# A change to a kernel

A Trainium2 kernel in raw Bass. Each change is traced through the code before it is run; then its result is given, and at the end why.

## The inputs

From the reference program:

~~~python
kernel_name = 'mk_seq_preln_d1_jaxref_r4_c6da50'
_drawn_inputs = setup_inputs
def setup_inputs(seed: int=0):
    np.random.seed(seed)
    _w = jnp.asarray
    def _L0_attn_setup():
        import jax, jax.numpy as jnp
        import numpy as np
        B, T, D = (4, 1024, 256)
        HD = 64
        H = D // HD
        C = 64
        key = jax.random.key(seed)
        k1, k2, k3 = jax.random.split(key, 3)
        out = jax.random.normal(k1, (B, T, D), jnp.float32)
        W_write = jax.random.normal(k2, (D, D), jnp.float32) * 0.03
        W_read = jax.random.normal(k3, (D, D), jnp.float32) * 0.03
        decay = jnp.full((H,), 4.6, jnp.float32)
        log_alpha = jnp.log(jnp.full((H,), 0.03, jnp.float32))
        return {'out': out, 'W_write': W_write, 'W_read': W_read, 'decay': decay, 'log_alpha': log_alpha}
    _L0_attn_in = _L0_attn_setup()
    def _L0_ffn_setup():
        import jax, jax.numpy as jnp
        import numpy as np
        NUM_EXPERTS = 8
        TOP_K = 2
        key = jax.random.key(seed)
        ks = jax.random.split(key, 6)
        B, S, D, F = (2, 512, 256, 1024)
        E = NUM_EXPERTS
        sd = 1.0 / np.sqrt(D)
        sf = 1.0 / np.sqrt(F)
        return {'x': jax.random.normal(ks[0], (B, S, D), dtype=jnp.float32), 'gate_w': jax.random.normal(ks[1], (E, D), dtype=jnp.float32) * sd, 'w1': jax.random.uniform(ks[2], (F, E, D), dtype=jnp.float32, minval=-sd, maxval=sd), 'b1': jax.random.uniform(ks[3], (E, F), dtype=jnp.float32, minval=-sd, maxval=sd), 'w2': jax.random.uniform(ks[4], (D, E, F), dtype=jnp.float32, minval=-sf, maxval=sf), 'b2': jax.random.uniform(ks[5], (E, D), dtype=jnp.float32, minval=-sf, maxval=sf)}
    _L0_ffn_in = _L0_ffn_setup()
    _d = {'L0_attn_out': _L0_attn_in['out'], 'L0_attn_W_write': _L0_attn_in['W_write'], 'L0_attn_W_read': _L0_attn_in['W_read'], 'L0_attn_decay': _L0_attn_in['decay'], 'L0_attn_log_alpha': _L0_attn_in['log_alpha'], 'L0_ffn_gate_w': _L0_ffn_in['gate_w'], 'L0_ffn_w1': _L0_ffn_in['w1'], 'L0_ffn_b1': _L0_ffn_in['b1'], 'L0_ffn_w2': _L0_ffn_in['w2'], 'L0_ffn_b2': _L0_ffn_in['b2']}
    _x0 = _d['L0_attn_out']
    _d['L0_attn_out'] = jax.random.normal(jax.random.fold_in(jax.random.key(seed), 1), (2, 2048, 256), dtype=_x0.dtype)
    del _x0
    return _d
def setup_inputs(seed=0):
    import zlib
    import numpy as np
    out = dict(_drawn_inputs(seed))
    spreads = {'L0_attn_decay': (4.599999904632568, 0.2), 'L0_attn_log_alpha': (-3.5065579414367676, 0.2)}
    factors = {'L0_ffn_b1': 8.0, 'L0_ffn_b2': 8.0}
    for name, (base, spread) in spreads.items():
        noise = np.random.default_rng([zlib.crc32(name.encode()), seed]).standard_normal(out[name].shape)
        drawn = base * np.exp(spread * noise) if base else spread * noise
        out[name] = jnp.asarray(drawn.astype(out[name].dtype))
    for name, factor in factors.items():
        out[name] = (out[name] * factor).astype(out[name].dtype)
    return out
~~~

## The kernel

This version passes the check below. Parts that the changes do not touch are left out, as marked.

~~~python
from contextlib import ExitStack
import numpy as np
import concourse.bass as bass
from concourse import mybir
F32 = mybir.dt.float32
F16 = mybir.dt.float16
BF16 = mybir.dt.bfloat16
I32 = mybir.dt.int32
U32 = mybir.dt.uint32
ALU = mybir.AluOpType
ACT = mybir.ActivationFunctionType
AX = mybir.AxisListType
P = 128
B, T, D = 2, 2048, 256
H, HD = 4, 64
E, F = 8, 1024
KD = D // P
MF = F // P
NCH = T // P
TOK = B * T
EPS = 1e-5
TILE = 256
# ... lines 23 to 29 left out
ROW = D + E + 1
WSCALE = 64.0
PIECE = 1024
NPIECE = E * 4
# ... lines 34 to 40 stand in the diff
assert sum(PIECES) == NPIECE
# ... lines 42 to 44 left out
LATE = NCH - 2
# ... lines 46 to 64 left out
def constants():
# ... lines 66 to 83 left out
    put("step", np.arange(TOK // TILE)[None, :] * TILE)
    put("upto", (np.arange(E)[None, :] <= np.arange(E)[:, None]).reshape(1, -1))
# ... lines 86 to 92 stand in the diff
        def sem(name):
            return ctx.enter_context(nc.semaphore(name))
# ... lines 95 to 102 left out
        ident = const_of("ident")
        before = const_of("before")
        before16 = sb("before16", [P, P], BF16)
# ... lines 106 to 113 stand in the diff
        decayM = sb("decayM", [P, 2, KD, P])
# ... lines 115 to 117 left out
        b1T = sb("b1T", [P, E, MF])
# ... lines 119 to 139 left out
        arena = sb("arena", [P, ARENA])
        at = [0]
        def carve(words):
            a = at[0]
            at[0] += words
            assert at[0] <= ARENA, at[0]
            return arena[:, a:a + words]
        xt = carve(2 * 2 * D).rearrange("p (s b d) -> p s b d", s=2, b=2)
        xn = carve(2 * 2 * D).rearrange("p (s b d) -> p s b d", s=2, b=2)
        xnT = carve(2 * 2 * KD * (P + 1)).bitcast(F16).rearrange("p (h s b k t) -> p h s b k t", h=2, s=2, b=2, k=KD)
# ... lines 150 to 152 left out
        scores = carve(2 * H * P).rearrange("p (b s k t) -> p b s k t", b=2, s=2, k=KD)
        state = carve(B * KD * HD).rearrange("p (b k i) -> p b k i", b=2, k=KD)
# ... lines 155 to 165 stand in the diff
        tile_rows = carve(2 * 4 * TILE // 2).rearrange("p (s w) -> p s w", s=2)
        turned = carve(2 * 2 * KD * TILE // 2).bitcast(F16).rearrange("p (s h k t) -> p s h k t", s=2, h=2, k=KD)
# ... lines 168 to 176 left out
        def small(w, dt=F32):
            a = small_at[0]
            small_at[0] += w
            v = tiny[:, a:a + w]
            return v if dt == F32 else v.bitcast(dt)
        by_batch = lambda v: v.rearrange("p (b e) -> p b e", b=B)
        stats1 = by_batch(small(B * 6))
        moments1 = by_batch(small(B * 2))
        rs1, shift1, gain1 = ([small(B) for _ in range(2)] for _ in range(3))
# ... lines 186 to 192 stand in the diff
        shifted = by_batch(small(B * E))
        masked = by_batch(small(B * E))
# ... lines 195 to 202 left out
        late_shifted = sb("late_shifted", [P, 2 * B * E])
# ... lines 204 to 206 left out
        mask_of = lambda m: mask[:] if m < LATE else late_mask[:, m - LATE]
# ... lines 208 to 230 stand in the diff
        x_in = [sem(f"x_in{s}") for s in range(2)]
        third_in = sem("third_in")
        decay_masked = sem("decay_masked")
        casts_done = sem("casts_done")
        first_gain = sem("first_gain")
        w_in = [sem(f"w_in{s}") for s in range(4)]
        row_out = [sem(f"row_out{s}") for s in range(ROWS)]
        x1_out = [sem(f"x1_out{s}") for s in range(2)]
        zrow_out = sem("zrow_out")
        S = {n: sem(n) for n in (
            "stats1_done", "moments1_done", "ve1_done", "rs1_done", "shift1_done", "gain1_done", "xn_done", "xT_ps", "xT_done", "xcol_done", "xlo_done",
# ... lines 242 to 248 stand in the diff
        wide_done = sem("wide_done")
        half_done = sem("half_done")
        table_step = sem("table_step")
        pad_out = sem("pad_out")
        padrow_done = sem("padrow_done")
        pad_sent = sem("pad_sent")
        b2_in = [sem(f"b2_in{s}") for s in range(2)]
        tile_ld = [sem(f"tile_ld{s}") for s in range(4)]
        rows_ld = [sem(f"rows_ld{s}") for s in range(2)]
        S2 = {n: sem(n) for n in ("gate_done", "turned_done", "thi_done", "tlo_done", "prep_done", "h_ps", "act_done", "hhi_done", "hhi_act_done", "split_done", "l2_done", "ylow_done", "ybias_done",
                                  "yout_done", "last_ps")}
        added = sem("added")
        block = ctx.enter_context(nc.Block())
        def active(n, lag):
            return 0 <= n - lag < NCH
        def reached(eng, name, n):
            if n >= 0:
                eng.wait_ge(S[name], n + 1)
# ... lines 267 to 282 left out
        def res_of(n):
            a = (n % 4) * (B * D)
            return res[:, a:a + B * D].rearrange("p (b d) -> p b d", b=B)
# ... lines 286 to 307 left out
        def _(sp):
            def load_x(n, par):
                reached(sp, "res_done", n - 2)
                reached(sp, "xn_done", n - 2)
                sp.dma_start(xt[:, par], both(x_rows, n)).then_inc(x_in[par], 16)
# ... lines 313 to 323 stand in the diff
                sp.dma_start(weights[:, o:o + PIECE], experts[j]).then_inc(w_in[j % 4], 16)
            def step(n):
                par = n % 2
# ... lines 327 to 331 left out
                if n == 3:
                    sp.wait_ge(setup_pool, 3)
# ... lines 334 to 392 left out
        def _(pool):
# ... lines 394 to 416 left out
            def casts():
# ... lines 418 to 421 left out
                for c in range(2):
                    a0 = CONST["padtoken"][0] + c
                    pool.tensor_copy(pad[:, c, ROW - 1:ROW].bitcast(I32), consts[:, a0:a0 + 1]).then_inc(casts_done, 1)
                pool.tensor_copy(padrow_i[:], const_of("padrow")).then_inc(padrow_done, 1)
            def step(n):
                par = n % 2
                if n == 2:
                    first_residual(0)
# ... lines 430 to 449 stand in the diff
                        for k in range(2):
                            at_bk = slot_i[:, m % ROWS, 2 * b + k:2 * b + k + 1]
                            pool.indirect_dma_start(
                                out=sent, out_offset=bass.IndirectOffsetOnAxis(ap=at_bk, axis=0),
                                in_=row[:, m % ROWS, b, :], in_offset=None).then_inc(row_out[m % ROWS], 16)
# ... lines 455 to 463 left out
                            in_=pad[:, c, :], in_offset=None).then_inc(pad_sent, 16)
# ... lines 465 to 472 stand in the diff
                if i > 0:
                    pool.wait_ge(added, 16 * UNIT[i])
                for u in units(i):
                    came(pool, "ybias_done", u)
                    at_u = tile_in[:, u % 8, E:E + 1].bitcast(I32)
                    pool.indirect_dma_start(
# ... lines 479 to 487 stand in the diff
        def _(a):
            for src, dst in ((decay, gam), (log_alpha, alphas)):
                a.dma_start(dst[:, 0:H], src.rearrange("(a h) -> a h", a=1).to_broadcast([P, H])).then_inc(decay_in, 16)
            a.wait_ge(decay_in, 32)
            a.activation(gam[:], gam[:], ACT.Exp, scale=-1.0).then_inc(setup_act, 1)
# ... lines 493 to 496 left out
            a.activation(decayK[:], lng[:, 0:H], ACT.Exp, scale=const_of("left")).then_inc(setup_act, 1)
            def fades():
# ... lines 499 to 502 left out
                a.activation(decayC[:], lng[:, H:H + KD], ACT.Exp, scale=float(P)).then_inc(setup_act, 1)
# ... lines 504 to 508 left out
            def split_high(j):
                a.wait_ge(w_in[j % 4], 16 * (j // 4 + 1))
# ... lines 511 to 521 stand in the diff
                n = rows_of(i)
                a.activation(turned[:, i % 2, 0, :, 0:n].rearrange("p k (g t) -> p k g t", t=SQ),
                             tileT[:, 0:KD * n].rearrange("p (g k t) -> p k g t", k=KD, t=SQ),
# ... lines 525 to 534 stand in the diff
                reached(a, "shift2_done", m)
                if m < 2:
# ... lines 537 to 543 stand in the diff
                s = m % 2
                reached(a, "xn_done", m)
                reached(a, "state_ps", m - 2)
                for h in range(H):
                    d = slice(h * HD, (h + 1) * HD)
                    last = a.activation(keys[:, s, :, d], xn[:, s, :, d], ACT.Copy,
                                        scale=decayK[:, h:h + 1])
# ... lines 551 to 566 left out
            def reads_high(m):
# ... lines 568 to 572 left out
                a.activation(readsT[:, 1 - s, :, :, 0:1].rearrange("p b k t -> p (b k) t"),
                             ps_read[:, :, :, P - 1:P].rearrange("p b k t -> p (b k) t"),
                             ACT.Copy).then_inc(S["read_done"], 1)
            def chunk_high(m):
                s = m % 2
# ... lines 578 to 583 stand in the diff
                if m < NCH:
# ... lines 585 to 591 left out
                a.activation(xnT[:, 0, s, :, :, P:P + 1].rearrange("p b k t -> p (b k) t"), src,
                             ACT.Copy).then_inc(S["xcol_done"], 1)
# ... lines 594 to 603 left out
            def step(n):
                if 1 < n:
                    last_column(n - 1)
                if active(n, 1):
                    chunk_high(n - 1)
                for j in splits(n)[0:1]:
# ... lines 610 to 625 stand in the diff
                    chunk_normalise(n)
                if active(n, 3):
                    normalise(n - 3)
                if n == NCH:
                    last_column(NCH)
# ... lines 631 to 648 stand in the diff
# ... lines 649 to 674 left out
            def gated_bias(i):
# ... lines 676 to 678 left out
                for u in units(i):
                    a.activation(yout[:, u % 4], b2_cur[:, i % 2], ACT.Copy,
                                 scale=gate_cur[:, u % 8:u % 8 + 1]).then_inc(S2["yout_done"], 1)
            def high_half(g):
                came(a, "act_done", g)
                came(a, "l2_done", g - 4)
                a.activation(h_hi[:, g % 4], act[:, g % 2], ACT.Copy).then_inc(S2["hhi_act_done"], 1)
            last_step()
            gelu(2)
# ... lines 688 to 694 stand in the diff
# ... lines 695 to 705 left out
# ... lines 706 to 711 stand in the diff
                                       in0=weights[:, (j + AHEAD) * PIECE:(j + AHEAD + 1) * PIECE], scalar=WSCALE,
                                       in1=halves[:, j * 2 * PIECE:j * 2 * PIECE + PIECE], op0=ALU.mult,
                                       op1=ALU.subtract).then_inc(S["wlo_done"], 1)
# ... lines 715 to 720 left out
            def largest(m):
                reached(v, "logit_done", m)
                for b in range(B):
                    last = v.max(top[:, b], logit[:, b])
                last.then_inc(S["top_done"], 1)
                reached(v, "top_done", m)
                v.tensor_tensor(shifted_of(m), logit, top[:, :, 0:1].to_broadcast([P, B, E]),
                                ALU.subtract).then_inc(S["shifted_done"], 1)
                for b in range(B):
                    last = v.max_index(top_at[:, b], top[:, b], logit[:, b])
                last.then_inc(S["top_at_done"], 1)
            def choose(m):
                reached(v, "top_at_done", m)
                v.tensor_tensor(pick[:], const_of("experts").unsqueeze(1).unsqueeze(1).to_broadcast([P, B, 2, E]),
                                top_at[:, :, 0:2].unsqueeze(3).to_broadcast([P, B, 2, E]),
                                ALU.is_equal).then_inc(S["pick_done"], 1)
                reached(v, "pick_done", m)
                reached(v, "rank_ps", m - 1)
                v.tensor_tensor(mask_of(m), pick[:, :, 0], pick[:, :, 1], ALU.add).then_inc(S["mask_done"], 1)
            def weigh_gates(m):
                reached(v, "exp_done", m)
                v.tensor_reduce(esum, shifted, AX.X, ALU.add).then_inc(S["esum_done"], 1)
                reached(v, "mask_done", m)
                v.tensor_tensor(masked, shifted, mask[:], ALU.mult).then_inc(S["masked_done"], 1)
            def late_place(m):
                reached(v, "rank_ps", m)
                reached(v, "base_done", m - 1)
                v.tensor_tensor(slots, ps_rank, base[:].unsqueeze(1).to_broadcast([P, B, E]),
                                ALU.add).then_inc(S["slots_done"], 1)
                scattered(v, m - ROWS)
                v.tensor_copy(row[:, m % ROWS, :, ROW - 1].bitcast(I32),
                              token_i[:, 2 * m:2 * m + 2]).then_inc(S["token_done"], 1)
                reached(v, "slots_done", m)
                v.tensor_tensor(base[:], ps_total, base[:], ALU.add).then_inc(S["base_done"], 1)
                v.tensor_tensor(picked[:], pick[:], slots.unsqueeze(2).to_broadcast([P, B, 2, E]),
                                ALU.mult).then_inc(S["picked_done"], 1)
                reached(v, "picked_done", m)
                with nc.allow_low_precision(reason="whole numbers below 2**24"):
                    v.tensor_reduce(slot_i[:, m % ROWS], picked[:].rearrange("p b k e -> p (b k) e"), AX.X,
                                    ALU.add).then_inc(S["slot_i_done"], 1)
# ... lines 761 to 777 left out
            def place(m):
                reached(v, "rank_ps", m)
                reached(v, "base_done", m - 1)
                if m == 0:
                    v.wait_ge(casts_done, 2)
                v.tensor_tensor(slots, ps_rank, base[:].unsqueeze(1).to_broadcast([P, B, E]),
                                ALU.add).then_inc(S["slots_done"], 1)
                reached(v, "esum_done", m)
                v.reciprocal(rsum, esum).then_inc(S["rsum_done"], 1)
                reached(v, "slots_done", m)
                v.tensor_tensor(base[:], ps_total, base[:], ALU.add).then_inc(S["base_done"], 1)
                v.tensor_tensor(picked[:], pick[:], slots.unsqueeze(2).to_broadcast([P, B, 2, E]),
                                ALU.mult).then_inc(S["picked_done"], 1)
                reached(v, "rsum_done", m)
                reached(v, "masked_done", m)
                scattered(v, m - ROWS)
                v.tensor_tensor(row[:, m % ROWS, :, D:D + E], masked, rsum.unsqueeze(2).to_broadcast([P, B, E]),
                                ALU.mult).then_inc(S["gates_done"], 1)
                v.tensor_copy(row[:, m % ROWS, :, ROW - 1].bitcast(I32),
                              token_i[:, 2 * m:2 * m + 2]).then_inc(S["token_done"], 1)
                reached(v, "picked_done", m)
                with nc.allow_low_precision(reason="whole numbers below 2**24"):
                    v.tensor_reduce(slot_i[:, m % ROWS], picked[:].rearrange("p b k e -> p (b k) e"), AX.X,
                                    ALU.add).then_inc(S["slot_i_done"], 1)
            def residual(m):
                reached(v, "proj_ps", m)
                reached(v, "res_done", m)
                v.tensor_tensor(res_of(m), ps_proj, res_of(m), ALU.add).then_inc(S["x1_done"], 1)
# ... lines 806 to 811 left out
            def residual_moments(m):
                reached(v, "stats2_done", m)
                reached(v, "ve2_done", m - 1)
                for b in range(B):
# ... lines 816 to 824 stand in the diff
# ... lines 825 to 831 left out
# ... lines 832 to 837 stand in the diff
                                                  in1=ps_state[:, :, k], op0=ALU.mult, op1=ALU.add)
                last.then_inc(S["state_done"], 1)
# ... lines 840 to 860 left out
            def chunk_queries(m):
# ... lines 862 to 868 left out
                last.then_inc(S["queries_done"], 1)
            def step(n):
                if n == NCH:
# ... lines 872 to 905 stand in the diff
                    split_low(j)
            def last_step():
# ... lines 908 to 929 stand in the diff
# ... lines 930 to 1057 left out
                        last = v.scalar_tensor_tensor(out=gate_cur[:, u % 8:u % 8 + 1], in0=const_of("place")[:, 0:1],
                                                      scalar=t_shift[:, n:n + 1], in1=own, op0=ALU.is_ge, op1=ALU.mult)
# ... lines 1060 to 1123 left out
            def projections_high():
                v.wait_ge(proj_in, 16)
                v.tensor_scalar(ww16[:, 0], ww_words, WSCALE, None, ALU.mult).then_inc(setup_dve, 1)
            def projections_low():
# ... lines 1128 to 1133 stand in the diff
            chunk_stats(1)
# ... lines 1135 to 1141 left out
            projections_high()
# ... lines 1143 to 1171 stand in the diff
                if g == NG + 2:
                    finish_last()
                elif g - 3 == GROUP[i + 1] - 1:
# ... lines 1175 to 1186 stand in the diff
                    low_tile(STARTS[g + 3])
# ... lines 1188 to 1220 left out
        def _(pe):
            three = [(k, x, w) for k in range(KD) for x, w in HIGH_LOW]
# ... lines 1223 to 1261 stand in the diff
                pe.matmul(ps_rank[:, 1], ones16[:], mask_of(m)[:, 0], start=False, stop=True, skip_group_check=True)
                pe.matmul(ps_total, ones16[:], mask_of(m)[:, 0], start=True, stop=False)
                pe.matmul(ps_total, ones16[:], mask_of(m)[:, 1], start=False, stop=True).then_inc(S["rank_ps"], 1)
# ... lines 1265 to 1320 left out
            def states(m):
# ... lines 1322 to 1327 stand in the diff
                        d, cols = slice(h % 2 * HD, (h % 2 + 1) * HD), slice(h * HD, (h + 1) * HD)
                        last = pe.matmul(ps_state[d, b, h // 2], keys[:, s, b, cols], vals[:, b, cols],
# ... lines 1330 to 1351 stand in the diff
            keep_warm(86)
            pe.wait_ge(const_in, 16)
            turn_chunk(0)
# ... lines 1355 to 1372 stand in the diff
                both_halves = halves[:, bass.ds(e * EW + (2 * (2 + m // 4) * PIECE + m % 4 * D), 2 * PIECE)]
# ... lines 1374 to 1382 left out
            def pair(f, z):
# ... lines 1384 to 1398 left out
                for r in range(4):
# ... lines 1400 to 1408 left out
                    if z is not None:
# ... lines 1410 to 1416 left out
                        at = slice(mm * cols + c * P, mm * cols + (c + 1) * P)
# ... lines 1418 to 1423 left out
            def last_groups():
                t = NT - 1
                for z, c in ((NG - 3, 0), (NG - 2, 0), (NG - 3, 1), (NG - 1, 0), (NG - 2, 1), (NG - 1, 1)):
                    came(pe, "split_done", z)
                    to = ps_y[(UNIT[t] + c) % 4]
                    for mm in range(2):
                        m = mm + 2 * (z - GROUP[t])
                        at = slice(mm * TILE + c * P, mm * TILE + (c + 1) * P)
# ... lines 1432 to 1435 left out
                    if z == NG - 1:
                        last.then_inc(S2["last_ps"], 1)
# ... lines 1438 to 1455 stand in the diff
                    if i + 1 == NE:
# ... lines 1457 to 1460 left out
def kernel(L0_attn_out, L0_attn_W_write, L0_attn_W_read, L0_attn_decay, L0_attn_log_alpha,
# ... lines 1462 to 1464 left out
    blocks = lambda w: np.ascontiguousarray(w.reshape(KD, P, -1).transpose(1, 0, 2))
# ... lines 1466 to 1469 left out
    arrays = {
# ... lines 1471 to 1476 stand in the diff
        "experts": np.ascontiguousarray(np.concatenate([w1, w2], axis=1).reshape(NPIECE, P, PIECE)),
# ... lines 1478 to 1488 left out
~~~

## The check

Each version is built for the chip and then run in the instruction-level simulator with its race detector on. The run must end, and the outputs must be finite and agree with the reference within bounds. A version can fail by a data race, a semaphore race, a deadlock, NaN or inf, wrong values, a read of memory that it has not written, or a refusal by the build. The simulator fills memory that was never written with NaN and refuses most reads of bytes that still belong to an earlier tile. The race detector takes semaphore waits and drains, with what follows from them, as order. Queue order serves between TensorE's matmuls and transposes, except in the row-tile case below; on another engine it does not order a compute instruction's write after an earlier compute instruction's read, whatever the distance. It also counts as data races, when nothing orders them, two engines on one PSUM bank and 32-partition quadrant, reads included; two matmuls from different row tiles of one tiling mode into one bank and quadrant; and two Pool instructions in which different Q7 cores both read or both write the same 16 partitions, the cores being counted from each operand's start partition. A wait on an engine's compute instruction covers its earlier compute instructions. Most reads of SBUF or PSUM bytes last written under another tensor's name are refused, padding included.

## Change 1, to the kernel above

~~~diff
--- before.py
+++ after.py
@@ -34,7 +34,7 @@
 EW = 4 * 2 * PIECE
 HIGH_LOW = ((0, 0), (0, 1), (1, 0))
 AHEAD = 2
-LAG = 5
+LAG = 4
 ROWS = 4
 PACED = 5
 PIECES = (0, 0, 1, 3, 3, 3, 3, 3, 2, 2, 2, 2, 2, 2, 2, 2)
@@ -86,7 +86,7 @@
     put("half", np.arange(TOK // HALF)[None, :] * HALF)
     put("tile", np.arange(NX)[None, :])
     return c
-def build(nc, x, w_write, w_read, decay, log_alpha, gate_w, experts, b1, b2, const, out):
+def build(nc, x, w_write, w_read, w_read_rows, decay, log_alpha, gate_w, experts, b1, b2, const, out):
     with ExitStack() as ctx:
         def sb(name, shape, dt=F32):
             return ctx.enter_context(nc.sbuf_tensor(name, shape, dt))
@@ -106,8 +106,14 @@
         ones16 = sb("ones16", [P, P], BF16)
         ww16 = sb("ww16", [P, 2, KD * D], F16)
         wwT16 = ww16[:].rearrange("p h (k d) -> p h k d", k=KD)
-        wrT = sb("wrT", [P, KD, D])
+        wrT = sb("wrT", [P, KD, D + E])
         gateT = sb("gateT", [P, KD, E])
+        gate16 = sb("gate16", [P, 2, KD, E], F16)
+        gate_x_part = sb("gate_x_part", [P, B, E])
+        sides = sb("sides", [P, 4, B])
+        roots = sb("roots", [P, B])
+        rs2_slots = sb("rs2_slots", [P, 2, B])
+        rs2_of = lambda m: rs2_slots[:, m % 2]
         gam = sb("gam", [P, H])
         lng = sb("lng", [P, H + KD])
         alphas = sb("alphas", [P, H + KD])
@@ -155,11 +161,12 @@
         end_early = at[0]
         res = carve(4 * 2 * D)
         readsT = carve(2 * 2 * KD * (P + 1)).rearrange("p (s b k t) -> p s b k t", s=2, b=2, k=KD)
-        xmT = carve(2 * D).rearrange("p (b k t) -> p b k t", b=2, k=KD)
         row_words = carve(ROWS * 2 * ROW)
         row = row_words.rearrange("p (s b w) -> p s b w", s=ROWS, b=2)
         ww_words = row_words[:, 0:KD * D]
         third_x = row_words[:, 4 * ROW:4 * ROW + 2 * D].rearrange("p (b d) -> p b d", b=2)
+        minus_mean = row_words[:, 2 * ROW:2 * ROW + P]
+        wr_rows = row_words[:, 6 * ROW:6 * ROW + KD * D].rearrange("p (j i) -> p j i", j=KD)
         x_of = lambda m: third_x if m == 2 else xt[:, m % 2]
         end_one = at[0]
         at[0] = 0
@@ -186,7 +193,7 @@
         ve1 = small(B)
         stats2 = by_batch(small(B * 6))
         moments2 = by_batch(small(B * 2))
-        ve2, rs2, shift2 = small(B), small(B), small(B)
+        ve2, shift2 = small(B), small(B)
         logit = by_batch(small(B * E))
         top = by_batch(small(B * 8))
         top_at = by_batch(small(B * 8, U32))
@@ -208,23 +215,35 @@
         shifted_of = lambda m: shifted if m < LATE else by_batch(late_shifted[:, (m - LATE) * B * E:(m - LATE + 1) * B * E])
         psum = ctx.enter_context(nc.psum_tensor("psum", [P, 8, 512], F32))
         ps_xT = psum[:, 0, :].rearrange("p (b k t) -> p b k t", b=2, k=KD)
-        ps_xT_of = lambda m: ps_xT if m != 1 else ps_mT
-        ps_mT = psum[:, 1, :].rearrange("p (b k t) -> p b k t", b=2, k=KD)
+        ps_xT_of = lambda m: ps_xT if m != 1 else ps_xT_one
+        ps_xT_one = psum[:, 7, :].rearrange("p (b k t) -> p b k t", b=2, k=KD)
         ps_rank = psum[:, 7, 0:B * E].rearrange("p (b e) -> p b e", b=B)
         ps_total = psum[:, 7, B * E:B * E + E]
-        ps_logit = psum[:, 1, 0:B * E].rearrange("p (b e) -> p b e", b=B)
+        ps_gate_mean = psum[:, 6, 0:E]
+        ps_wr_gate = psum[:, 6, 0:KD * E].rearrange("p (k e) -> p k e", k=KD)
         ps_val = psum[:, 2, :].rearrange("p (b d) -> p b d", b=2)
         ps_score = psum[:, 3:5, :].rearrange("p s (b w) -> p s b w", b=2)
         ps_read = psum[:, 5, :].rearrange("p (b k t) -> p b k t", b=2, k=KD)
-        ps_state = psum[:, 6, 0:B * KD * HD].rearrange("p (b k i) -> p b k i", b=2, k=KD)
-        ps_proj = psum[:, 7, :].rearrange("p (b d) -> p b d", b=2)
+        ps_state = psum[:, 1, 0:B * KD * HD].rearrange("p (b k i) -> p b k i", b=2, k=KD)
+        ps_gate_x = psum[:, 1, B * KD * HD:B * KD * HD + B * E].rearrange("p (b e) -> p b e", b=B)
+        ps_both = psum[:, 6:8, 0:D + E]
+        ps_proj = ps_both[:, :, 0:D]
+        ps_gate_read = ps_both[:, :, D:D + E]
         ps_h = psum[:, 3:5, :]
-        ps_y = [psum[:, bank, :].rearrange("p (l d) -> p l d", l=2) for bank in (0, 2, 5, 6)]
+        ps_y = [psum[:, bank, :].rearrange("p (l d) -> p l d", l=2) for bank in (0, 2, 5, 1)]
         const_in = sem("const_in")
         decay_in = sem("decay_in")
         proj_in = sem("proj_in")
         read_in = sem("read_in")
         gate_in = sem("gate_in")
+        b1_in = sem("b1_in")
+        rows_in = sem("rows_in")
+        mean_set = sem("mean_set")
+        gate_mean_ps = sem("gate_mean_ps")
+        gate_centred = sem("gate_centred")
+        gate_halves = sem("gate_halves")
+        wr_gate_ps = sem("wr_gate_ps")
+        wr_gate_done = sem("wr_gate_done")
         setup_act = sem("setup_act")
         setup_dve = sem("setup_dve")
         setup_pool = sem("setup_pool")
@@ -242,7 +261,7 @@
             "res_done", "keys_done", "queries_done", "val_ps", "val_done", "score_ps", "score_done",
             "read_ps", "read_done", "state_ps", "state_done", "proj_ps",
             "x1_done", "stats2_done", "moments2_done", "ve2_done", "rs2_done", "shift2_done", "xm_done",
-            "mT_ps", "mT_done", "logit_ps", "logit_done", "top_done", "top_at_done", "shifted_done", "exp_done",
+            "root_done", "side_done", "gate_x_ps", "gate_x_done", "logit_done", "top_done", "top_at_done", "shifted_done", "exp_done",
             "pick_done", "mask_done", "esum_done", "rsum_done", "masked_done", "rank_ps", "slots_done",
             "picked_done", "slot_i_done", "base_done", "gates_done", "token_done", "whi_done", "wlo_done")}
         early_done = sem("early_done")
@@ -313,11 +332,12 @@
             load_x(0, 0)
             load_x(1, 1)
             sp.dma_start(consts[:], const).then_inc(const_in, 16)
+            sp.dma_start(gateT[:], gate_w).then_inc(gate_in, 16)
             sp.dma_start(third_x, both(x_rows, 2)).then_inc(third_in, 16)
             sp.dma_start(ww_words, w_write.rearrange("p k d -> p (k d)")).then_inc(proj_in, 16)
-            sp.dma_start(wrT[:], w_read).then_inc(read_in, 16)
-            sp.dma_start(gateT[:], gate_w).then_inc(gate_in, 16)
-            sp.dma_start(b1T[:], b1).then_inc(gate_in, 16)
+            sp.dma_start(wr_rows, w_read_rows).then_inc(rows_in, 16)
+            sp.dma_start(wrT[:, :, 0:D], w_read).then_inc(read_in, 16)
+            sp.dma_start(b1T[:], b1).then_inc(b1_in, 16)
             def load_piece(j):
                 reached(sp, "wlo_done", j - 4)
                 o = (j + AHEAD) * PIECE
@@ -430,20 +450,28 @@
                 for lag, moments, ve, rs, shift, got, mid, end, last, used, ago in (
                         (0, moments1, ve1, rs1[par], shift1[par], "moments1_done", "ve1_done", "rs1_done",
                          "shift1_done", "res_done", 1),
-                        (3, moments2, ve2, rs2, shift2, "moments2_done", "ve2_done", "rs2_done", "shift2_done",
+                        (3, moments2, ve2, rs2_of(n - 3), shift2, "moments2_done", "ve2_done", "rs2_done", "shift2_done",
                          "xm_done", 0)):
                     if active(n, lag):
                         m = n - lag
                         reached(pool, got, m)
                         reached(pool, used, m - ago - 1)
+                        if lag == 3:
+                            reached(pool, "exp_done", m - 2)
                         pool.tensor_scalar(ve, moments[:, :, 1], EPS, None, ALU.add)
                         pool.tensor_scalar(shift, moments[:, :, 0], -1.0, None, ALU.mult).then_inc(S[mid], 1)
                         reached(pool, mid, m)
                         pool.tensor_tensor(rs, ve, minus_half[:].to_broadcast([P, B]), ALU.pow).then_inc(S[end], 1)
                         reached(pool, end, m)
                         pool.tensor_tensor(shift, shift, rs, ALU.mult).then_inc(S[last], 1)
-                if active(n, 5):
-                    m = n - 5
+                if active(n, 0):
+                    reached(pool, "gate_x_done", n - 4)
+                    pool.tensor_tensor(roots[:], ve1, rs1[par], ALU.mult).then_inc(S["root_done"], 1)
+                    reached(pool, "root_done", n)
+                    pool.tensor_scalar(sides[:, n % 4], roots[:], 1.0 / WSCALE, 1.0 / WSCALE, ALU.mult,
+                                       ALU.add).then_inc(S["side_done"], 1)
+                if active(n, 4):
+                    m = n - 4
                     for name in ("token_done", "xm_done", "gates_done", "slot_i_done"):
                         reached(pool, name, m)
                     for b in range(B):
@@ -465,8 +493,8 @@
             stage_one(step, 0)
             def add(i):
                 if i == 0:
-                    pool.wait_ge(x1_out[0], 16 * 6)
-                    pool.wait_ge(x1_out[1], 16 * 5)
+                    for s in range(2):
+                        pool.wait_ge(x1_out[s], 16 * len(range(s, NCH - LAG, 2)))
                 if i == NE:
                     stored(pool)
                 in_tile(pool, i)
@@ -479,9 +507,8 @@
                         out=out, out_offset=bass.IndirectOffsetOnAxis(ap=at_u, axis=0),
                         in_=yout[:, u % 4], in_offset=None, compute_op=ALU.add).then_inc(added, 16)
             step(NCH + 2)
+            add(0)
             step(NCH + 3)
-            add(0)
-            step(NCH + 4)
             for i in range(1, NT):
                 add(i)
         @block.scalar
@@ -511,11 +538,14 @@
                 reached(a, "wlo_done", j - AHEAD)
                 a.activation(halves[:, j * 2 * PIECE:j * 2 * PIECE + PIECE], weights[:, (j + AHEAD) * PIECE:(j + AHEAD + 1) * PIECE],
                              ACT.Copy, scale=WSCALE).then_inc(S["whi_done"], 1)
-            def normed_transposed(m):
-                reached(a, "mT_ps", m)
-                reached(a, "logit_ps", m - 1)
-                a.activation(xmT.rearrange("p b k t -> p (b k t)"), ps_mT.rearrange("p b k t -> p (b k t)"),
-                             ACT.Copy).then_inc(S["mT_done"], 1)
+            def scale_gate(m):
+                reached(a, "gate_x_ps", m)
+                reached(a, "state_done", min(m, NCH - 2))
+                reached(a, "side_done", m)
+                reached(a, "logit_done", m - 1)
+                for b in range(B):
+                    last = a.activation(gate_x_part[:, b], ps_gate_x[:, b], ACT.Copy, scale=sides[:, m % 4, b:b + 1])
+                last.then_inc(S["gate_x_done"], 1)
             def high_tile(i):
                 came(a, "turned_done", i)
                 came(a, "h_ps", GROUP[max(i - 1, 0)] - 1)
@@ -525,10 +555,18 @@
                              ACT.Copy).then_inc(S2["thi_done"], 1)
             def exponential(m):
                 reached(a, "shifted_done", m)
-                a.activation(shifted, shifted, ACT.Exp).then_inc(S["exp_done"], 1)
+                reached(a, "rs2_done", m)
+                for b in range(B):
+                    last = a.activation(shifted[:, b], shifted[:, b], ACT.Exp, scale=rs2_of(m)[:, b:b + 1])
+                last.then_inc(S["exp_done"], 1)
             def late_exponential():
                 reached(a, "shifted_done", NCH - 1)
-                a.activation(late_shifted[:], late_shifted[:], ACT.Exp).then_inc(S["exp_done"], 2)
+                for m in (LATE, NCH - 1):
+                    reached(a, "rs2_done", m)
+                    for b in range(B):
+                        last = a.activation(shifted_of(m)[:, b], shifted_of(m)[:, b], ACT.Exp,
+                                            scale=rs2_of(m)[:, b:b + 1])
+                last.then_inc(S["exp_done"], 2)
             def ready_gelu():
                 a.activation(warm[:], zcol[:, 0], ACT.Gelu_apprx_tanh)
             def normalise(m):
@@ -537,7 +575,7 @@
                     a.wait_ge(setup_dve, 9)
                 scattered(a, m - ROWS)
                 for b in range(B):
-                    last = a.activation(row[:, m % ROWS, b, 0:D], res_of(m)[:, b], ACT.Identity, scale=rs2[:, b:b + 1],
+                    last = a.activation(row[:, m % ROWS, b, 0:D], res_of(m)[:, b], ACT.Identity, scale=rs2_of(m)[:, b:b + 1],
                                         bias=shift2[:, b:b + 1])
                 last.then_inc(S["xm_done"], 1)
             def chunk_keys(m):
@@ -578,6 +616,7 @@
                 reached(a, "xT_ps", m)
                 reached(a, "score_ps", m - 2)
                 reached(a, "val_ps", m - 2)
+                reached(a, "gate_x_ps", m - 2)
                 a.activation(xnT[:, 0, s, :, :, 0:P].rearrange("p b k t -> p (b k) t"),
                              ps_xT_of(m).rearrange("p b k t -> p (b k) t"), ACT.Copy).then_inc(S["xT_done"], 1)
             def last_column(m):
@@ -610,16 +649,16 @@
                     split_high(j)
                 if active(n, 1):
                     chunk_residual(n - 1)
-                if active(n, 5):
-                    exponential(n - 5)
+                if active(n, 3):
+                    scale_gate(n - 3)
+                if active(n, 4):
+                    exponential(n - 4)
                 if 1 <= n < NCH:
                     chunk_keys(n - 1)
                 for j in splits(n)[1:2] if len(splits(n)) > 2 else ():
                     split_high(j)
                 if active(n, 2):
                     chunk_values(n - 2)
-                if active(n, 4):
-                    normed_transposed(n - 4)
                 for j in splits(n)[2:] if len(splits(n)) > 2 else splits(n)[1:]:
                     split_high(j)
                 if active(n, 0):
@@ -631,18 +670,17 @@
                 if active(n, 2):
                     reads_high(n - 2)
             def last_step():
-                exponential(NCH - 4)
                 chunk_values(NCH - 1)
-                normed_transposed(NCH - 3)
+                scale_gate(NCH - 2)
+                exponential(NCH - 3)
+                ready_gelu()
                 high_tile(0)
                 reads_high(NCH - 1)
-                exponential(NCH - 3)
-                ready_gelu()
                 gelu(0)
                 normalise(NCH - 2)
+                scale_gate(NCH - 1)
                 gelu(1)
                 high_tile(1)
-                normed_transposed(NCH - 2)
             decay_table()
             chunk_high(0)
             chunk_high(1)
@@ -688,7 +726,6 @@
             normalise(NCH - 1)
             gelu(3)
             gelu(4)
-            normed_transposed(NCH - 1)
             high_half(4)
             for g in range(5, NG + 3):
                 if g < NG:
@@ -706,6 +743,7 @@
         @block.vector
         def _(v):
             v.memset(ones16[:], 1.0).then_inc(setup_dve, 1)
+            v.memset(minus_mean, -1.0 / D).then_inc(mean_set, 1)
             def split_low(j):
                 reached(v, "whi_done", j)
                 v.scalar_tensor_tensor(out=halves[:, j * 2 * PIECE + PIECE:(j + 1) * 2 * PIECE],
@@ -816,9 +854,10 @@
                     last = v.bn_aggr(moments2[:, b], stats2[:, b])
                 last.then_inc(S["moments2_done"], 1)
             def logits(m):
-                reached(v, "logit_ps", m)
+                reached(v, "proj_ps", m)
+                reached(v, "gate_x_done", m)
                 reached(v, "top_at_done", m - 1)
-                v.tensor_copy(logit, ps_logit).then_inc(S["logit_done"], 1)
+                v.tensor_tensor(logit, ps_gate_read, gate_x_part[:], ALU.add).then_inc(S["logit_done"], 1)
             def chunk_stats(m):
                 s = m % 2
                 reached(v, "moments1_done", m - 1)
@@ -832,6 +871,7 @@
             def carry(m):
                 reached(v, "state_ps", m)
                 reached(v, "read_ps", m)
+                reached(v, "gate_x_ps", m)
                 reached(v, "state_done", m - 1)
                 for k in range(KD):
                     last = v.scalar_tensor_tensor(out=state[:, :, k], in0=state[:, :, k], scalar=decayC[:, k:k + 1],
@@ -872,34 +912,33 @@
                     early_count()
                 if active(n, 0):
                     chunk_stats(n)
-                if active(n, 5):
-                    largest(n - 5)
+                if active(n, 4):
+                    largest(n - 4)
                 if active(n, 3):
                     carry(n - 3)
                 if active(n, 0):
                     moments(n)
-                if active(n, 5):
-                    choose(n - 5)
+                if active(n, 4):
+                    choose(n - 4)
                 if active(n, 1):
                     chunk_low(n - 1)
                 if active(n, 1):
                     chunk_queries(n - 1)
                 if active(n, 3):
                     residual(n - 3)
+                    logits(n - 3)
                 for j in splits(n)[0:1]:
                     split_low(j)
                 if active(n, 3):
                     residual_stats(n - 3)
-                if active(n, 5):
-                    weigh_gates(n - 5)
+                if active(n, 4):
+                    weigh_gates(n - 4)
                 if active(n, 3):
                     residual_moments(n - 3)
                 if active(n, 2):
                     weigh_scores(n - 2)
-                if active(n, 5):
-                    place(n - 5)
                 if active(n, 4):
-                    logits(n - 4)
+                    place(n - 4)
                 if n == NCH:
                     early_table()
                 for j in splits(n)[1:]:
@@ -908,22 +947,21 @@
                 reached(v, "xcol_done", NCH - 1)
                 v.tensor_copy(xnT[:, 1, (NCH - 1) % 2, :, :, P:P + 1].rearrange("p b k t -> p (b k) t"),
                               zcol[:]).then_inc(S["xlo_done"], 1)
-                largest(NCH - 4)
+                largest(NCH - 3)
                 carry(NCH - 2)
-                choose(NCH - 4)
+                choose(NCH - 3)
                 weigh_scores(NCH - 1)
-                weigh_gates(NCH - 4)
+                weigh_gates(NCH - 3)
                 residual(NCH - 2)
+                logits(NCH - 2)
                 turn(0)
                 residual_stats(NCH - 2)
                 residual_moments(NCH - 2)
-                logits(NCH - 3)
                 low_tile(0)
-                largest(NCH - 3)
-                place(NCH - 4)
-                choose(NCH - 3)
+                largest(NCH - 2)
+                place(NCH - 3)
+                choose(NCH - 2)
                 prepare(0)
-                weigh_gates(NCH - 3)
                 turn(1)
             count = [0]
             def link(ins):
@@ -1128,6 +1166,19 @@
                 v.wait_ge(setup_dve, 8)
                 v.scalar_tensor_tensor(out=ww16[:, 1], in0=ww_words, scalar=WSCALE, in1=ww16[:, 0], op0=ALU.mult,
                                        op1=ALU.subtract).then_inc(setup_dve, 1)
+            def centre_gate():
+                v.wait_ge(gate_mean_ps, 1)
+                v.tensor_tensor(gateT[:], gateT[:], ps_gate_mean.unsqueeze(1).to_broadcast([P, KD, E]),
+                                ALU.add).then_inc(gate_centred, 1)
+            def gate_in_halves():
+                v.wait_ge(gate_centred, 1)
+                v.tensor_scalar(gate16[:, 0], gateT[:], WSCALE, None, ALU.mult).then_inc(gate_halves, 1)
+                v.wait_ge(gate_halves, 1)
+                v.scalar_tensor_tensor(out=gate16[:, 1], in0=gateT[:], scalar=WSCALE, in1=gate16[:, 0], op0=ALU.mult,
+                                       op1=ALU.subtract).then_inc(gate_halves, 1)
+            def read_gate():
+                v.wait_ge(wr_gate_ps, 1)
+                v.tensor_copy(wrT[:, :, D:D + E], ps_wr_gate).then_inc(wr_gate_done, 1)
             chunk_stats(0)
             moments(0)
             forget()
@@ -1143,29 +1194,31 @@
             chunk_low(1)
             projections_low()
             chunk_queries(0)
+            centre_gate()
             v.wait_ge(decay_masked, 4)
             weigh_scores(0)
             chunk_queries(1)
+            gate_in_halves()
             for j in splits(2):
                 split_low(j)
+            read_gate()
             full_steps(step, 3)
             last_step()
-            m = NCH - 3
             split(0)
             split(1)
             low_tile(1)
             residual(NCH - 1)
+            logits(NCH - 1)
             residual_stats(NCH - 1)
             residual_moments(NCH - 1)
-            place(m)
-            logits(m + 1)
-            largest(m + 1)
-            choose(m + 1)
+            largest(NCH - 1)
             split(2)
             prepare(1)
+            late_place(NCH - 2)
+            choose(NCH - 1)
             split(3)
-            late_place(m + 1)
             turn(2)
+            late_place(NCH - 1)
             split(4)
             for g in range(5, NG + 3):
                 i = GROUP_TILE[g - 3]
@@ -1175,12 +1228,6 @@
                     finish(i)
                 if g < NG:
                     split(g)
-                if g == 5:
-                    logits(m + 2)
-                    largest(m + 2)
-                    choose(m + 2)
-                if g == 6:
-                    late_place(m + 2)
                 if g + 4 in STARTS:
                     turn(STARTS[g + 4])
                 if g + 3 in STARTS:
@@ -1223,39 +1270,53 @@
             def keep_warm(times):
                 for _ in range(times):
                     pe.matmul(psum[:, 6, 0:P], ones16[:], ones16[:], start=True, stop=True)
-            def turn_normed(m):
-                reached(pe, "xm_done", m)
-                reached(pe, "logit_done", m - 1)
-                for b in range(B):
-                    for k in range(KD):
-                        last = pe.transpose(ps_mT[:, b, k], row[:, m % ROWS, b, k * P:(k + 1) * P], ident)
-                last.then_inc(S["mT_ps"], 1)
+            def mean_gate():
+                pe.wait_ge(gate_in, 16)
+                pe.wait_ge(mean_set, 1)
+                for k in range(KD):
+                    last = pe.matmul(ps_gate_mean, minus_mean, gateT[:, k], start=(k == 0), stop=(k == KD - 1))
+                last.then_inc(gate_mean_ps, 1)
+            def gate_through_reads():
+                pe.wait_ge(gate_centred, 1)
+                pe.wait_ge(rows_in, 16)
+                for k in range(KD):
+                    for j in range(KD):
+                        last = pe.matmul(ps_wr_gate[:, k], wr_rows[:, j, k * P:(k + 1) * P], gateT[:, j],
+                                         start=(j == 0), stop=(j == KD - 1))
+                last.then_inc(wr_gate_ps, 1)
+            def gate_x(m):
+                s = m % 2
+                reached(pe, "gate_x_done", m - 1)
+                reached(pe, "state_done", m - 1)
+                reached(pe, "xlo_done", m)
+                if m == 0:
+                    pe.wait_ge(gate_halves, 2)
+                for b in range(B):
+                    for at, (k, x, w) in enumerate(three):
+                        last = pe.matmul(ps_gate_x[:, b], xnT[:, x, s, b, k, 0:P], gate16[:, w, k],
+                                         start=(at == 0), stop=(at == len(three) - 1))
+                last.then_inc(S["gate_x_ps"], 1)
             def project(m):
                 s = m % 2
                 reached(pe, "read_done", m)
                 if m == 0:
                     pe.wait_ge(read_in, 16)
+                    pe.wait_ge(wr_gate_done, 1)
+                    reached(pe, "queries_done", 1)
                 reached(pe, "x1_done", m - 1)
-                reached(pe, "base_done", m - 3)
+                reached(pe, "logit_done", m - 1)
+                reached(pe, "base_done", m - 2)
                 for b in range(B):
                     for k in range(KD):
-                        last = pe.matmul(ps_proj[:, b], readsT[:, s, b, k, 0:P], wrT[:, k], start=(k == 0),
+                        last = pe.matmul(ps_both[:, b], readsT[:, s, b, k, 0:P], wrT[:, k], start=(k == 0),
                                          stop=(k == KD - 1))
                 last.then_inc(S["proj_ps"], 1)
-            def score_experts(m):
-                reached(pe, "mT_done", m)
-                if m == 0:
-                    pe.wait_ge(gate_in, 32)
-                for b in range(B):
-                    for k in range(KD):
-                        last = pe.matmul(ps_logit[:, b], xmT[:, b, k], gateT[:, k], start=(k == 0),
-                                         stop=(k == KD - 1))
-                last.then_inc(S["logit_ps"], 1)
             def rank(m):
                 reached(pe, "mask_done", m)
                 if m == 0:
                     pe.wait_ge(casts_done, 3)
-                reached(pe, "x1_done", min(m + 2, NCH - 1))
+                reached(pe, "x1_done", min(m + 1, NCH - 1))
+                reached(pe, "logit_done", min(m + 1, NCH - 1))
                 if m > NCH - LAG:
                     reached(pe, "base_done", m - 1)
                 pe.matmul(ps_rank, before16[:], mask_of(m), start=True, stop=True)
@@ -1322,6 +1383,7 @@
                 s = m % 2
                 reached(pe, "val_done", m)
                 reached(pe, "state_done", m - 1)
+                reached(pe, "gate_x_done", m - 1)
                 reached(pe, "keys_done", m)
                 for b in range(B):
                     for h in range(H):
@@ -1330,22 +1392,20 @@
                                          start=True, stop=True)
                 last.then_inc(S["state_ps"], 1)
             def step(n):
+                if active(n, 3):
+                    gate_x(n - 3)
                 if active(n, 1):
                     turn_chunk(n - 1)
                 if active(n, 3):
                     project(n - 3)
-                if active(n, 4):
-                    turn_normed(n - 4)
                 if active(n, 2):
                     values(n - 2)
                 if active(n, 2):
                     weigh(n - 2)
-                if active(n, 5):
-                    rank(n - 5)
+                if active(n, 4):
+                    rank(n - 4)
                 if 2 <= n <= NCH:
                     states(n - 2)
-                if active(n, 4):
-                    score_experts(n - 4)
                 if active(n, 2):
                     reads(n - 2)
             pe.wait_ge(setup_dve, 1)
@@ -1355,18 +1415,20 @@
             keep_warm(12)
             turn_chunk(1)
             keep_warm(16)
+            mean_gate()
             weigh(0)
             values(0)
             reads(0)
             states(0)
+            gate_through_reads()
             full_steps(step, 3)
-            turn_normed(NCH - 3)
+            gate_x(NCH - 2)
             values(NCH - 1)
             weigh(NCH - 1)
             project(NCH - 2)
-            score_experts(NCH - 3)
+            gate_x(NCH - 1)
             reads(NCH - 1)
-            rank(NCH - 4)
+            rank(NCH - 3)
             def w1_of(e, k, lo, m):
                 return halves[:, bass.ds(e * EW + ((2 * k + lo) * PIECE + m * P), P)]
             def w2_of(e, m):
@@ -1438,18 +1500,13 @@
             pair(0, None)
             pair(1, None)
             project(NCH - 1)
-            turn_normed(NCH - 2)
             pair(2, None)
-            rank(NCH - 3)
-            score_experts(NCH - 2)
+            rank(NCH - 2)
             pair(3, 0)
-            rank(NCH - 2)
+            rank(NCH - 1)
             pair(4, 1)
-            turn_normed(NCH - 1)
             pair(5, 2)
-            score_experts(NCH - 1)
             pair(6, 3)
-            rank(NCH - 1)
             for g in range(7, NG):
                 i = GROUP_TILE[g]
                 if (i + 1 - NE) % 4 == 0 and NE <= i + 1 < NT and g == GROUP[i + 1] - 1:
@@ -1471,6 +1528,7 @@
         "x": np.ascontiguousarray(L0_attn_out),
         "w_write": blocks(np.asarray(L0_attn_W_write).T),
         "w_read": blocks(np.asarray(L0_attn_W_read).T),
+        "w_read_rows": blocks(np.asarray(L0_attn_W_read)),
         "decay": np.ascontiguousarray(L0_attn_decay),
         "log_alpha": np.ascontiguousarray(L0_attn_log_alpha),
         "gate_w": blocks(np.asarray(L0_ffn_gate_w).T),
~~~

### Trace

1. Hunks in order.
- LAG goes from 5 to 4. `build` gains `w_read_rows`.
- `wrT` widens to D+E=264. New tensors are `gate16`, `gate_x_part`, `sides` (4 slots), `roots` and `rs2_slots` (2 slots).
- `xmT` leaves the arena. `minus_mean` and `wr_rows` alias `row_words`.
- PSUM: ps_xT_one is in bank 7, the gate setup in bank 6, state and gate_x in bank 1, and ps_both in banks 6 and 7. `ps_y` takes bank 1 for 6.
- New semaphores include `b1_in`, `rows_in`, `mean_set`, `gate_centred`, `gate_halves`, `wr_gate_ps`, `wr_gate_done`, and in S `root_done`, `side_done`, `gate_x_ps`, `gate_x_done`.
- SP: gateT loads earlier, and b1T now increments `b1_in`.
- Pool: roots and sides, scatter at lag 4, add(0) one step earlier.
- ACT: scale_gate, and the exponential scaled by rs2.
- DVE: logits is an add, and the chain is one step shorter.
- PE: mean_gate, gate_through_reads and gate_x replace turn_normed and score_experts.

2. Arena aliases, with ROW=265 and a slot of 530 words. ww_words is 0..512, minus_mean 530..658, third_x 1060..1572, wr_rows 1590..2102, out of 2120 words. They are disjoint. minus_mean is set by DVE under `mean_set`, which PE awaits; wr_rows is loaded under `rows_in`, which PE awaits. Does normalise(1) or normalise(3) overwrite them too early? Each follows `proj_ps` of its chunk through the moments, and project comes after mean_gate and gate_through_reads in PE order. Closed.

3. Bank 6 in setup. mean_gate writes it, centre_gate reads it, and gate_through_reads begins with `pe.wait_ge(gate_centred, 1)`. read_gate reads it, and project(0) has `pe.wait_ge(wr_gate_done, 1)`. Bank 7 holds chunk 1's transpose until DVE is through; project(0) has `reached(pe, "queries_done", 1)`. Some of ACT's reads of that bank lie in left-out setup lines. The widened output is 264 fp32, inside one bank.

4. Bank 1, m=0. states(0) runs in setup and gate_x(0) heads step 3. carry(0) has `reached(v, "gate_x_ps", m)`, so DVE reads after gate_x. scale_gate(0) has `reached(a, "state_done", min(m, NCH - 2))`, so ACT reads after carry. states(1) waits state_done(0) and gate_x_done(0). At m=15, gate_x waits state_done(14) and gate_x_done(14), and the min gives 14. gate_x's first matmul clears only bits over the bank, not data (the Trainium skill's PSUM page), so the state sums stay readable. Every pair is ordered.

5. Banks 6 and 7 in the loop, step n=8: project(5), then rank(4). rank(4) waits x1_done(5) and logit_done(5), so bank 7 is free. project(6) waits base_done(4), which comes after place(4) read ps_rank and ps_total. At the end rank(14) uses min(15,15) and follows project(15). Ordered.

6. xnT. gate_x(m) reads slot m%2 in step m+3. chunk_high(m+2), in that step, has `reached(a, "gate_x_ps", m - 2)`. chunk_low is left out; the first write of the slot is held. `xlo_done` at m covers the low half.

7. Pool. roots reads ve1 and rs1 after rs1_done, and `root_done` is awaited before sides. Does the next roots write race with the sides read? Step n+1 waits ve1_done(n+1), a later Pool instruction than sides(n), which covers it. sides slot n%4 is guarded by gate_x_done(n-4). rs2 slot reuse waits exp_done(m-2) and xm_done(m-1).

8. Deadlock at the tail. ACT scale_gate(14) needs carry(14), which DVE issues before residual(14). PE gate_x(15) needs gate_x_done(14). DVE place(13) needs rank(13), which needs logit_done(14), issued before it. rank(14) sits after pair(2); DVE has split(0), split(1) and logits(15) ahead of late_place(14). choose(15) follows late_place(14), so `pick` survives, and rank(15) then feeds late_place(15). No cycle among the printed lines.

9. Arithmetic. Centred gate on x1 times rs2 equals the old logits. Dropping the positive rs2 keeps the top choice and returns as the Exp scale. sides is (sqrt(var)+1)/64, which fits a residual of x plus xn; first_residual is left out.

10. Now the removed blocks and the waits that went with them. score_experts held `pe.wait_ge(gate_in, 32)`. The 32 was 16 from gateT and 16 from b1T, so that wait also published b1T to every later consumer of PE results. After the change, `sp.dma_start(b1T[:], b1).then_inc(b1_in, 16)` counts on a new semaphore, and the only wait on gate_in in the diff is `pe.wait_ge(gate_in, 16)`.

11. Question: who awaits `b1_in`? The name is new, so any use must be on an added line. Added lines with it are its creation and its increment, and nothing else. Unchanged lines cannot name it.

12. Could another wait cover b1T? read_in, rows_in and gate_in belong to other DMAs. Later SP loads of `weights` count on `w_in`, which ACT awaits. The Trainium skill's DMA page says that completion is not FIFO per issuing engine, and that a reader must wait on the completion semaphore of the DMA concerned. So a `w_in` wait does not stand for b1T. If an unseen consumer waited on gate_in for 32, it would hang instead, since gate_in now reaches only 16.

13. The readers of b1T, the layer-one bias, are left out. The tensor has no use except to be read in the expert stage. Whichever engine reads it, the DMA write and that read have no printed order. In time the load lands long before, so values and written bytes would look right; the failure would be one of order.

14. add(0): the x1_out counts are 16*6 for each parity, chunks 0..11, with 12=NCH-LAG. That is consistent with stores made before add.

15. Weighing. Banks 1, 6 and 7, the aliases and the slot reuse all close. The one place that does not is the b1T load, whose completion nobody awaits. The forecast is a data race between that DMA and the first read of b1T. The doubt is whether the detector lets later waits on the same SP queue cover it.

Verdict before the run: it fails with a data race (chance of passing: 23 in 100).

### Result

The version passed the check. It also gave the right result on a Trainium2 chip.

## Why change 1 passed

A near version failed with a data race:

~~~text
RaceCondition: Single-core race (core 0)
WRITE(arena) without proper synchronization with prior op READ(arena) which is PE instruction #1467, but this WRITE is only synchronized with PE instructions through #1444.
Prior Instruction I-11697 :  PE Matmult out=[dt.float32@psum_set+776:[[4096, 128], [1, 8]]] in=[dt.float16@gate16_set+24:[[32, 128], [1, 8]], dt.float16@arena_set+4999:[[25264, 128], [1, 128]]] start_tensor_calc=False stop_tensor_calc=False tile_size=(128, 128) tile_position=(0, 0) 
[cut]
~~~

From that version to this one:

~~~diff
--- before.py
+++ after.py
@@ -672,13 +672,13 @@
             def last_step():
                 chunk_values(NCH - 1)
+                scale_gate(NCH - 2)
                 exponential(NCH - 3)
                 ready_gelu()
-                scale_gate(NCH - 2)
                 high_tile(0)
                 reads_high(NCH - 1)
                 gelu(0)
                 normalise(NCH - 2)
+                scale_gate(NCH - 1)
                 gelu(1)
-                scale_gate(NCH - 1)
                 high_tile(1)
             decay_table()
@@ -1427,4 +1427,5 @@
             weigh(NCH - 1)
             project(NCH - 2)
+            gate_x(NCH - 1)
             reads(NCH - 1)
             rank(NCH - 3)
@@ -1499,5 +1500,4 @@
             pair(0, None)
             pair(1, None)
-            gate_x(NCH - 1)
             project(NCH - 1)
             pair(2, None)
~~~

The riskiest spot is the handover of `arena`. The second stage carves it again, so `gate_x(NCH - 1)`, which reads `xnT` there, must finish before second-stage writes reach those bytes.

In this version PE issues `gate_x(NCH - 1)` right after `project(NCH - 2)`, ahead of `reads(NCH - 1)` and `pair(0, None)`. The check takes a wait on an engine's compute instruction to cover its earlier compute instructions, so any wait on a pair now covers `gate_x(15)` too.

The near version issued it after `pair(1, None)`. Its message names a matmul with `psum_set+776` (bank 1, batch 1), `gate16_set+24` (low half, k=1) and `arena_set+4999`, which is 903 = 7*129 halves into `xnT`: high half, slot 1, batch 1, k=1. That is the eleventh of `gate_x`'s twelve matmuls, in an odd chunk, likely 15. It is #1467, while the writer was ordered only through #1444, ahead of all twelve. The writer's name is cut; likely a second-stage write held by an earlier pair's signal.

Moving `scale_gate(NCH - 2)` up on ACT gives the earlier `gate_x(15)` its `gate_x_done(14)` sooner; whether that move was needed is not run.

The trace in hindsight. Steps 12, 13 and 15 went wrong. Steps 10 and 11 hold: no line waits on `b1_in`. Step 12 then took "completion is not FIFO" as settling it. The Trainium skill's DMA page limits that with a k = 1 example: each semaphore increment is a strongly ordered write that lands after every earlier write of its SDMA engine. `sp.dma_start(weights[:, o:o + PIECE], experts[j])` spans 128 partitions, so it uses all 16 engines. It is issued from SP after the b1T load, and ACT awaits the full count at `a.wait_ge(w_in[j % 4], 16 * (j // 4 + 1))`. By that rule the b1T data has landed by then, for a reader behind the splits. How the detector models this is not shown; it reported nothing.

Of the writes over `xnT`, step 6 looked only at the next stage-one write of a slot, and step 8 treated the tail mainly for cycles. No step asked when the re-carved arena overwrites `xnT` after `gate_x(15)`; the printed `gate_x(NCH - 1)` ahead of `pair(0, None)` bears on that.

To carry over. When a late read of a reused buffer is added, check that it is issued before the instruction whose signal the next owner awaits. When a DMA wait disappears, check whether a later awaited DMA from the same issuer uses every SDMA engine the earlier one used before calling it unordered.
